# A change to a kernel

A Trainium2 kernel in raw Bass. Each change is traced through the code before it is run; then its result is given, and at the end why.

## The inputs

The reference program's inputs, by name, type and shape:

~~~text
L0_attn_x: float32 [2, 1024, 256]
L0_attn_Wq: float32 [256, 256]
L0_attn_Wk: float32 [256, 256]
L0_attn_Wv: float32 [256, 256]
L0_attn_Wo: float32 [256, 256]
L0_ffn_w_gate_up: float32 [2048, 256]
L0_ffn_w_down: float32 [256, 1024]
L1_attn_Wq: float32 [2048, 256]
L1_attn_Wk: float32 [512, 256]
L1_attn_Wv: float32 [512, 256]
L1_attn_Wo: float32 [256, 2048]
L1_attn_Wkc: float32 [32, 128]
L1_attn_Wgslc: float32 [16, 256]
L1_attn_Wgswa: float32 [16, 256]
L1_ffn_w_gate: float32 [1024, 256]
L1_ffn_w_up: float32 [1024, 256]
L1_ffn_w_down: float32 [256, 1024]
L2_attn_W_in: float32 [256, 4640]
L2_attn_b_in: float32 [4640]
L2_attn_conv_w: float32 [2560, 4]
L2_attn_conv_b: float32 [2560]
L2_attn_A_log: float32 [32]
L2_attn_D_param: float32 [32]
L2_attn_dt_bias: float32 [32]
L2_attn_norm_w: float32 [2048]
L2_attn_W_out: float32 [2048, 256]
L2_attn_b_out: float32 [256]
L2_attn_mup_vector: float32 [4640]
L2_ffn_w1: float32 [704, 256]
L2_ffn_w2: float32 [704, 256]
L2_ffn_w3: float32 [256, 704]
L3_attn_Ws: float32 [256, 32]
L3_attn_Wa: float32 [256, 32]
L3_attn_Wo: float32 [256, 256]
L3_attn_bo: float32 [256]
L3_ffn_router_w: float32 [256, 16]
L3_ffn_W1: float32 [16, 256, 512]
L3_ffn_W2: float32 [16, 512, 256]
~~~

## The kernel

This version passes the check below. Parts that the changes do not touch are left out, as marked.

~~~python
import numpy as np
from contextlib import ExitStack
import concourse.bass as bass
from concourse import mybir
F32 = mybir.dt.float32
U32 = mybir.dt.uint32
I32 = mybir.dt.int32
F32R = mybir.dt.float32r
ALU = mybir.AluOpType
ACT = mybir.ActivationFunctionType
AX = mybir.AxisListType
T = 2048
NT = 16
D = 256
NEG = -1.0e30
X0, XNT0, CONST0, WA0, WF0, WK0, EX0, END = 0, 4096, 8192, 9216, 22224, 28672, 52000, 53200
EW0 = END - 14 * 2048
R0 = END - 24832
SLOTS = (2 * T + 16 * 127) // 128
class Signal:
    def __init__(self, sem, base):
        self.sem, self.base = sem, base
class Waits:
    def __init__(self, engine):
        self.engine, self.had = engine, {}
    def wait_ge(self, signal, n):
        n = n + signal.base if n > 0 else 0
        if n > self.had.get(signal.sem.name, 0):
            self.had[signal.sem.name] = n
            self.engine.wait_ge(signal.sem, n)
class Slots:
    def __init__(self, n):
        self.n, self.at, self.freed = n, -1, [None] * n
    def take(self, name, count):
        self.at = (self.at + 1) % self.n
        before, self.freed[self.at] = self.freed[self.at], (name, count)
        return self.at, before
class Order:
    def __init__(self):
        self.steps, self.count, self.no = [], {}, {}
    def add(self, *step):
        n = self.count.get(step[0], 0)
        self.count[step[0]] = n + 1
        self.no[step] = n
        self.steps.append(step)
class Tally:
    def __init__(self):
        self.n, self.at = 0, {}
    def add(self, *key):
        self.n += 1
        self.at[key] = self.n
class Net:
    def __init__(self, nc, ctx, ins, outs):
        self.nc, self.ctx, self.ins, self.outs = nc, ctx, ins, outs
        with nc.sbuf_tensor("whole", [128, END], F32) as self.whole:
            pass
        self.front = ctx.enter_context(nc.sbuf_tensor("front", [128, R0], F32))
        with nc.sbuf_tensor("back", [128, END - R0], F32) as self.back:
            pass
        self.rounded = ctx.enter_context(nc.sbuf_tensor("rounded", [128, END - R0], F32R))
        self.PS = ctx.enter_context(nc.psum_tensor("ps", [128, 8, 512], F32))
# ... lines 62 to 66 left out
        self.ident = self.sb(CONST0, 128)
        self.mask = self.sb(CONST0 + 128, 128)
        self.ones = self.sb(CONST0 + 256, 128)
        self.eps = self.sb(CONST0 + 384, 1)
        self.misc = CONST0 + 400
    def flag(self, name, total):
        if name not in self.sems:
            self.sems[name] = self.ctx.enter_context(self.nc.semaphore(name))
            self.made[name] = 0
        base = self.made[name]
        self.made[name] += total
        return Signal(self.sems[name], base)
    def view(self, tensor, at, shape):
        n = int(np.prod(shape))
        assert 0 <= at and at + n <= tensor.shape[1]
        v = tensor[:, at:at + n]
        if len(shape) == 2:
            v = v.rearrange("p (a b) -> p a b", a=shape[0])
        elif len(shape) == 3:
            v = v.rearrange("p (a b c) -> p a b c", a=shape[0], b=shape[1])
        return v
    def sbr(self, at, *shape):
        return self.view(self.rounded, at - R0, shape)
    def sbw(self, at, *shape):
        return self.view(self.whole, at, shape)
    def sb(self, at, *shape):
        if at >= R0:
            return self.view(self.back, at - R0, shape)
        return self.view(self.front, at, shape)
# ... lines 96 to 100 left out
    def dve(self, e, w):
        pass
    def pool(self, e, w):
        pass
    def sp(self, e, w):
        pass
class Barrier(Stage):
    def __init__(self, net):
        self.all = net.flag("all_done", 4)
# ... lines 110 to 115 left out
    def dve(self, e, w):
        e.drain().then_inc(self.all.sem, 1)
        w.wait_ge(self.all, 4)
    def pool(self, e, w):
        e.drain().then_inc(self.all.sem, 1)
        w.wait_ge(self.all, 4)
    def sp(self, e, w):
        w.wait_ge(self.all, 4)
class Begin(Stage):
    def __init__(self, net):
        self.net = net
        self.x = net.flag("x_in", 16)
        self.blank = net.flag("blank", 2)
        self.const = net.flag("consts", 2)
# ... lines 130 to 133 left out
    def dve(self, e, w):
        w.wait_ge(self.const, 2)
        w.wait_ge(self.x, 16)
    def pool(self, e, w):
        k = self.net
        e.memset(k.ones, 1.0)
        e.memset(k.eps, 1e-5)
        e.memset(k.ident, 0.0).then_inc(self.blank.sem, 1)
        e.memset(k.mask, 0.0).then_inc(self.blank.sem, 1)
        w.wait_ge(self.blank, 2)
        e.affine_select(out=k.ident, in_=k.ident, compare_op=ALU.not_equal, fill=1.0, base=0, pattern=[[-1, 128]],
                        channel_multiplier=1).then_inc(self.const.sem, 1)
        e.affine_select(out=k.mask, in_=k.mask, compare_op=ALU.is_ge, fill=NEG, base=0, pattern=[[-1, 128]],
                        channel_multiplier=1).then_inc(self.const.sem, 1)
        w.wait_ge(self.const, 2)
# ... lines 149 to 157 stand in the diff
            e.dma_start(dst, self.net.ins[src]).then_inc(self.arrived.sem, 16)
class Norm(Stage):
    def __init__(self, net, XN=None, work=WK0):
        self.net, self.XN = net, XN
# ... lines 162 to 208 left out
class Ffn(Stage):
    def __init__(self, net, Wgu, Wd, load, work=WK0):
        self.net, self.Wgu, self.Wd, self.load = net, Wgu, Wd, load
        self.tmp = [net.sb(work + 512 * i, 512) for i in range(3)]
        self.H = [net.sb(work + 1536 + 4096 * i, 8, 512) for i in range(2)]
        self.order = Order()
        for tt in range(5):
# ... lines 216 to 227 left out
    def pe(self, e, w):
        PS, XNT = self.net.PS, self.net.XNT
        w.wait_ge(self.load.arrived, self.load.total)
        for step in self.order.steps:
# ... lines 232 to 261 left out
        X, PS = self.net.X, self.net.PS
        for step in self.order.steps:
# ... lines 264 to 277 left out
class Heads(Stage):
    def __init__(self, net, gates):
        self.net, self.gates = net, gates
        self.units = [(b, g, qt) for b in range(2) for g in range(4) for qt in range(8)]
        order = self.order = Order()
        order.add("v", 0)
        ready, rest, end = [], [], None
        for n, (b, g, qt) in enumerate(self.units):
# ... lines 286 to 313 left out
        bank = Slots(3)
        self.bank = {}
# ... lines 316 to 340 left out
        self.mk = s("a_masked", 256)
        self.mx = s("a_max", 256)
        self.ex = s("a_exp", 256)
        self.rc = s("a_recip", 256)
        self.rg = s("a_recip_gate", 256 if gates else 0)
        self.np = s("a_norm_pool", 192)
# ... lines 347 to 355 left out
        sb = net.sb
        self.Q = sb(WK0, 4, 1024)
        self.Kt = sb(WK0 + 4096, 1024)
        self.aT = sb(WK0 + 9216, 4, 1024)
        work = WK0 + (13568 if gates else 13312)
        self.P = [sb(work + 4096 * i, 4, 1024) for i in range(2)]
        self.PT = [sb(work + 8192 + 512 * i, 512) for i in range(3)]
# ... lines 363 to 371 left out
    def take(self, w, key):
        i, before = self.bank[key]
        if before:
            w.wait_ge(self.freed[before[0]], before[1])
        return self.net.PS[:, 4 + i, :]
# ... lines 377 to 380 left out
        qt = self.units[n][2]
# ... lines 382 to 387 left out
    def pe_turn(self, e, w, step):
        _, n, j = step
# ... lines 390 to 426 left out
    def dve_end(self, e, w, n, h):
# ... lines 428 to 436 left out
        if h == 3:
            w.wait_ge(self.rg if self.gates else self.rc, i + 1)
# ... lines 439 to 441 left out
    def pool_end(self, e, w, n, h):
        if h < 3:
            st, nk = self.st[n % 2], 128 * (self.units[n][2] + 1)
            w.wait_ge(self.rg if self.gates else self.rc, 4 * n + h + 1)
            r = 3 if self.gates else 2
            e.tensor_scalar(self.P[n % 2][:, h, :nk], self.P[n % 2][:, h, :nk], st[:, r, h:h + 1], 1.0, ALU.mult,
                            ALU.mult).then_inc(self.np.sem, 1)
    def dve_out(self, e, w, step):
        _, group, i = step
        m = self.order.no[step]
        x = self.net.X[:, (group // 4) * 8 + i:(group // 4) * 8 + i + 2, :]
# ... lines 453 to 490 stand in the diff
            at = [((i + 0.5) / len(l) * r, n, i) for n, (l, r) in enumerate(lists) for i in range(len(l))]
            for _, n, i in sorted(at):
                order.add(*lists[n][0][i])
        def proj(k):
            return [("proj", k, x, tt) for x in range(2) for tt in range(2)]
        def first(u):
            q = units[u][3]
            return [("s1", u, t, r, h) for t in range(4) for r in range(q + 1) for h in range(4)] + [("max", u), ("mt", u)]
        def second(u):
            out = []
# ... lines 501 to 508 stand in the diff
        order.add("kq", 1)
        for i in range(8):
            order.add("v", 0, i)
        merge((first(0), 1))
        for u in range(16):
            k = u // 4
            if u == 8:
                for i in range(8):
                    order.add("v", 1, i)
            lists = [(second(u), 1)]
# ... lines 519 to 541 stand in the diff
                for i in range(2):
                    self.slot[step + (i,)] = ring.take("d", step + (i,))
                    p.add(*step, i)
                    d.add(*step, i)
# ... lines 546 to 558 stand in the diff
                    d.add("less", step[1])
                d.add("high", step[1])
                d.add(*step)
# ... lines 562 to 607 stand in the diff
                _, k, x, tt = step
                tok = slice(k // 2 * 1024 + tt * 512, k // 2 * 1024 + tt * 512 + 512)
                c = slice(k % 2 * 128, k % 2 * 128 + 128)
                for i in range(2):
# ... lines 612 to 614 left out
                    t.then_inc(P.sem, 1)
            elif kind == "v":
                _, b, i = step
# ... lines 618 to 621 left out
                t.then_inc(P.sem, 1)
            elif kind == "s1":
                _, u, t4, r, h = step
                q = self.units[u][3]
# ... lines 626 to 637 stand in the diff
                t.then_inc(P.sem, 1)
            elif kind == "mt":
                u = step[1]
# ... lines 641 to 697 stand in the diff
        w.wait_ge(self.load.arrived, self.load.total)
        for i in range(2):
            e.activation(self.W[0][i], self.W[0][i], ACT.Copy, scale=0.25).then_inc(self.scaled.sem, 1)
        for step in self.order.steps:
            kind = step[0]
            if kind == "proj":
# ... lines 704 to 727 stand in the diff
                elif u > 0:
                    w.wait_ge(self.products, self.pn["pv", u - 1, self.blocks(u - 1) - 2 + j])
                e.activation(self.PT[j % 2][:, 2 * a:2 * a + 2, c:512], PS[:, 2 * a:2 * a + 2, c:512],
# ... lines 731 to 740 stand in the diff
        for step in self.order.steps:
            kind = step[0]
            if kind == "proj":
                _, k, x, tt = step
                o = slice(tt * 512, tt * 512 + 512)
                w.wait_ge(self.products, self.pn[step + (0,)])
                if x or k:
                    before = (k, 0, tt) if x else (k - 1, 1, tt)
                    w.wait_ge(self.pooled, self.gn[("proj", *before)])
                e.tensor_tensor(self.ra[tt], self.bank(step + (0,)), self.Tc[:, o], ALU.mult).then_inc(D.sem, 1)
                w.wait_ge(self.products, self.pn[step + (1,)])
                if (k, x, tt) != (0, 0, 0):
                    before = (k, x, 0) if tt else (k, 0, 1) if x else (k - 1, 1, 1)
                    w.wait_ge(self.pooled, self.gn[("turn", *before)])
                e.tensor_tensor(self.rb, self.bank(step + (1,)), self.Ts[:, o], ALU.mult).then_inc(D.sem, 1)
            elif kind == "s1":
                _, u, t, r, h = step
                n = min(512, 128 * (4 * self.units[u][3] + t + 1) - 512 * r)
                w.wait_ge(self.products, self.pn[step])
                if u > 1:
                    w.wait_ge(D, self.dn["max", u - 2])
                e.tensor_reduce(self.nm[u % 2][:, r, t, h:h + 1], self.bank(step)[:, 0:n], AX.X, ALU.max,
                                negate=True).then_inc(D.sem, 1)
            elif kind == "max":
                u = step[1]
                nm = self.nm[u % 2]
                q = self.units[u][3]
                w.wait_ge(D, self.dn["s1", u, 3, q, 3])
# ... lines 769 to 809 stand in the diff
                _, k, x, tt = step
                o = slice(tt * 512, tt * 512 + 512)
                w.wait_ge(self.results, self.dn[step + (1,)])
# ... lines 813 to 829 stand in the diff
                z = step[1]
                k, s = z // 2, z % 2
# ... lines 832 to 847 stand in the diff
        self.Wq = sb(WA0, 2, 2048)
        self.Wk, self.Wv = sb(WA0 + 4096, 2, 512), sb(WA0 + 5120, 2, 512)
        self.Wo = sb(WA0 + 6144, 16, 256)
        self.Tc, self.Ts = sb(WA0 + 10240, 1024), sb(WA0 + 11264, 1024)
        self.Wg = sb(WA0 + 12288, 2, 32)
        self.tmp = [sb(EX0 + 512 * i, 512) for i in range(2)]
        self.V = sb(WK0 + 5120, 8, 512)
        self.G = sb(WK0 + 13312, 16, 16)
        self.sg = sb(WK0 + 13568, 16, 32)
        self.scale = float(np.float32(1.0) / np.sqrt(np.float32(128.0)))
        self.load = Load(net, "w_attn", [(self.Wq, "l1_wq"), (self.Wk, "l1_wk"), (self.Wv, "l1_wv"),
                                         (self.Wo, "l1_wo"), (self.Tc, "l1_tc"), (self.Ts, "l1_ts"),
                                         (self.Wg, "l1_wg")])
    def plan(self, net):
        Heads.__init__(self, net, True)
    def pe(self, e, w):
        net, PS, XNT = self.net, self.net.PS, self.net.XNT
# ... lines 865 to 871 left out
        for step in self.order.steps:
# ... lines 873 to 881 left out
            elif kind == "proj":
                G = step[1]
# ... lines 884 to 895 left out
            elif kind == "score":
                _, n, h = step
# ... lines 898 to 902 left out
            elif kind == "mul":
                _, n, j = step
# ... lines 905 to 911 left out
            elif kind == "out":
                _, G, i = step
# ... lines 914 to 921 left out
        PS = self.net.PS
# ... lines 923 to 927 left out
        for step in self.order.steps:
# ... lines 929 to 948 left out
        PS = self.net.PS
        w.wait_ge(self.sig, 16)
        e.tensor_tensor(self.G, self.sg[:, :, 0:16], self.sg[:, :, 16:32], ALU.add).then_inc(self.gate.sem, 1)
        for step in self.order.steps:
# ... lines 953 to 976 left out
        for step in self.order.steps:
# ... lines 978 to 992 left out
    def __init__(self, net):
        self.net = net
        self.zero = net.sb(CONST0 + 784, 128)
        self.blank = net.flag("clear_blank", 1)
        self.done = net.flag("clear_done", 16)
    def pool(self, e, w):
        e.memset(self.zero, 0.0).then_inc(self.blank.sem, 1)
# ... lines 1000 to 1005 left out
        self.net = net
        sb, m = net.sb, net.misc
# ... lines 1008 to 1012 left out
        self.sel = [net.sbr(R0 + 128 * i, 128) for i in range(2)]
# ... lines 1014 to 1029 left out
        self.pair = net.sbr(EX0 + 1056, 64)
# ... lines 1031 to 1039 left out
        self.load = Load(net, "w_attn", [(self.Win, "l2_win"), (self.Wout, "l2_wout"), (self.vec, "l2_vec"),
                                         (self.dv, "l2_dt"), (self.bout, "l2_bout")])
class MambaBias(Stage):
    def __init__(self, net, mem):
        self.net, self.mem = net, mem
        self.read = net.flag("b_read", 1)
    def dve(self, e, w):
        m = self.mem
        w.wait_ge(m.load.arrived, m.load.total)
        e.tensor_tensor(m.bm, m.bin, m.mup, ALU.mult)
        e.drain().then_inc(self.read.sem, 1)
    def pool(self, e, w):
        net, m = self.net, self.mem
        for i in range(4):
            e.tensor_copy(m.ident4[:, i * 128:i * 128 + 128], net.ident)
        w.wait_ge(m.load.arrived, m.load.total)
        w.wait_ge(self.read, 1)
        for i in range(NT):
            e.tensor_tensor(net.X[:, i, :], net.X[:, i, :], m.bout, ALU.add)
class MambaSteps(Stage):
    def __init__(self, net, mem):
        self.net, self.m = net, mem
# ... lines 1062 to 1071 left out
        self.high = s("d_high", 4)
    def pe(self, e, w):
        net, m = self.net, self.m
# ... lines 1075 to 1088 left out
        net, m = self.net, self.m
# ... lines 1090 to 1095 left out
        rows = net.sb(WK0 + 12304, 2048)
# ... lines 1097 to 1101 left out
        net, m = self.net, self.m
# ... lines 1103 to 1157 left out
    def pool(self, e, w):
        m, ident = self.m, self.net.ident
        e.memset(m.mhalf, -0.5)
        e.tensor_tensor(m.pair, ident[:, 0:64], ident[:, 64:128], ALU.add)
        e.memset(m.RAW[:, :, 0:3], 0.0)
class MambaScan(Stage):
    def __init__(self, net, mem):
        self.net, self.m = net, mem
        order = self.order = Order()
# ... lines 1167 to 1204 left out
        self.pn, self.an, self.dn, self.gn = p.at, a.at, d.at, g.at
        ring_a, ring_b = Slots(2), Slots(3)
        self.slot = {}
        for step in order.steps:
# ... lines 1209 to 1256 left out
        self.products = net.flag("m_products", p.n)
        self.activations = net.flag("m_activations", a.n)
        self.results = net.flag("m_dve_results", d.n)
        self.pooled = net.flag("m_pool_results", g.n)
        self.crep = [net.flag("m_crep%d" % i, 64 * 16) for i in range(2)]
        self.w12 = net.flag("w_ffn", 16)
    A, B, S, Y = (0, 1), (2, 3, 4), 7, (5, 6)
# ... lines 1264 to 1269 left out
    def take(self, w, key, banks):
        i, before = self.slot[key]
        if before:
            engine, freed = before
            if engine == "a":
                w.wait_ge(self.activations, self.an[freed])
            else:
                w.wait_ge(self.results, self.dn[freed])
        return self.net.PS[:, banks[i], :]
    def bank(self, key, banks):
        return self.net.PS[:, banks[self.slot[key][0]], :]
    def pe(self, e, w):
        net, m, P = self.net, self.m, self.products
        ident, XNT = net.ident, net.XNT
        S = net.PS[:, self.S, 0:256].rearrange("p (c d) -> p c d", c=4)
        for step in self.order.steps:
# ... lines 1286 to 1390 left out
        net, m, A = self.net, self.m, self.activations
        for step in self.order.steps:
# ... lines 1393 to 1433 left out
    def dve(self, e, w):
        net, m, D = self.net, self.m, self.results
        S = net.PS[:, self.S, 0:256].rearrange("p (c d) -> p c d", c=4)
        for step in self.order.steps:
# ... lines 1438 to 1532 left out
        net, m, G = self.net, self.m, self.pooled
        for step in self.order.steps:
# ... lines 1535 to 1573 left out
        for step in self.order.steps:
# ... lines 1575 to 1590 left out
        self.net, self.m, self.scan = net, mem, scan
# ... lines 1592 to 1596 left out
        self.high = net.flag("q_high", 8)
        self.sum = net.flag("q_sum", 3)
# ... lines 1599 to 1601 left out
        self.low = net.flag("q_low", 3)
# ... lines 1603 to 1614 left out
        net, m, st = self.net, self.m, self.st
# ... lines 1616 to 1632 left out
    def pool(self, e, w):
        for i in range(8):
            tt, k = i // 2, i % 2
            tok = slice(tt * 512, tt * 512 + 512)
            w.wait_ge(self.high, i + 1)
            e.tensor_tensor(self.XL[:, k, tok], self.net.XNT[:, k, tok], self.XH[:, k, tok], ALU.subtract)
# ... lines 1639 to 1641 left out
    def __init__(self, net, q, work=WA0):
        self.net, self.q = net, q
# ... lines 1644 to 1646 left out
        self.order = Order()
        for tt in range(5):
# ... lines 1649 to 1659 left out
    def rows(f):
        return 64 if f == 5 else 128
    def pe(self, e, w):
        PS, q = self.net.PS, self.q
        XP = (q.XH, q.XL)
        for step in self.order.steps:
# ... lines 1666 to 1703 left out
        X, PS = self.net.X, self.net.PS
        for step in self.order.steps:
# ... lines 1706 to 1719 left out
    def pool(self, e, w):
        for n in range(24):
            tt, f = n // 6, n % 6
            r = self.rows(f)
            w.wait_ge(self.hi, n + 1)
            w.wait_ge(self.d, 2 * (tt - 1))
            e.tensor_tensor(self.H[tt % 2][:r, 1, f, :], self.prod[n % 3][:r, :], self.H[tt % 2][:r, 0, f, :],
                            ALU.subtract).then_inc(self.lo.sem, 1)
class Memory3:
    def __init__(self, net):
        sb = net.sb
        P0 = WA0
        self.Wsa = sb(P0, 2, 64)
        self.Wo = sb(P0 + 128, 2, 256)
# ... lines 1734 to 1744 left out
        self.load = Load(net, "w_attn", [(self.Wsa, "l3_wsa"), (self.Wo, "l3_wo"), (self.bo, "l3_bo"),
                                         (self.Wr, "l3_wr")])
# ... lines 1747 to 1749 left out
    def __init__(self, net, first, last, signal=None):
        self.net, self.first, self.last = net, first, last
        self.arrived = signal or net.flag("w_experts", 32 * 16)
        self.after = None
# ... lines 1754 to 1761 left out
    def __init__(self, net, mem):
        self.net, self.m = net, mem
        self.read = net.flag("b_read", 1)
    def dve(self, e, w):
        e.drain().then_inc(self.read.sem, 1)
    def pool(self, e, w):
        X = self.net.X
        w.wait_ge(self.m.load.arrived, self.m.load.total)
        w.wait_ge(self.read, 1)
        for i in range(NT):
            e.tensor_tensor(X[:, i, :], X[:, i, :], self.m.bo, ALU.add)
class Router(Stage):
    def __init__(self, net, mem, clear):
        self.net, self.m, self.clear = net, mem, clear
        MW, sb = mem.MW, net.sb
        self.tables = [sb(MW + 256 * i, 16, 16) for i in range(6)]
        self.base = sb(MW + 1536, 17, 16)
# ... lines 1779 to 1787 left out
        self.blank = s("r_blank", 1)
# ... lines 1789 to 1804 left out
        net, m = self.net, self.m
        PS = net.PS
# ... lines 1807 to 2055 left out
    def pool(self, e, w):
        m = self.m
        if self.b == 1:
            for i in range(NT):
                for n in range(2):
                    e.indirect_dma_start(m.YT[:, n, i, :], None, self.net.yg,
                                         m.row(n, i)).then_inc(self.got[i // 4].sem, 16)
# ... lines 2063 to 2156 left out
class Stored(Stage):
    def __init__(self, net, experts):
        self.x = experts
    def pool(self, e, w):
        for i in range(3):
            w.wait_ge(self.x.out[i], 16 * len(range(i, SLOTS, 3)))
class End(Stage):
    def __init__(self, net):
        self.net = net
        self.out = net.flag("out", 16)
    def sp(self, e, w):
        e.dma_start(self.net.outs["out"], self.net.X).then_inc(self.out.sem, 16)
        w.wait_ge(self.out, 16)
def stages(net):
# ... lines 2171 to 2180 stand in the diff
    out += [clear, h.load, f, Norm(net), Barrier(net)]
    h.plan(net)
    out += [h, Barrier(net), Ffn(net, Wgu, Wd, f), Barrier(net)]
    m = Mamba(net)
# ... lines 2185 to 2198 left out
def build(nc, ins, outs):
    with ExitStack() as ctx:
# ... lines 2201 to 2204 left out
        def _(e):
# ... lines 2206 to 2209 left out
        def _(e):
# ... lines 2211 to 2214 left out
        def _(e):
# ... lines 2216 to 2219 left out
        def _(e):
# ... lines 2221 to 2224 left out
        def _(e):
# ... lines 2226 to 2228 left out
def kmajor(w):
    k, n = w.shape
    return np.ascontiguousarray(w.reshape(k // 128, 128, n).transpose(1, 0, 2))
# ... lines 2232 to 2235 left out
def layout(i):
    a = {}
    a["x"] = np.ascontiguousarray(i["L0_attn_x"].reshape(16, 128, 256).transpose(1, 0, 2))
    h = np.arange(16)[:, None] * 16
    turned = (h + np.concatenate([np.arange(8, 16), np.arange(8)])[None]).ravel()
    a["l0_wq"] = kmajor(i["L0_attn_Wq"].T)
    a["l0_wqs"] = kmajor(i["L0_attn_Wq"].T[:, turned])
# ... lines 2243 to 2251 stand in the diff
    a["l0_wgu"] = kmajor(i["L0_ffn_w_gate_up"].T)
    a["l0_wd"] = kmajor(i["L0_ffn_w_down"].T)
    a["l1_wq"] = kmajor(i["L1_attn_Wq"].T)
    a["l1_wk"] = kmajor(i["L1_attn_Wk"].T)
# ... lines 2256 to 2284 left out
def kernel(**inputs):
# ... lines 2286 to 2290 left out
    ins = {k: nc.dram_tensor(k, v.shape, mybir.dt.from_np(v.dtype), kind="ExternalInput").ap()
           for k, v in arrays.items()}
    outs = {"out": nc.dram_tensor("out", (128, 16, 256), F32, kind="ExternalOutput").ap()}
# ... lines 2294 to 2296 left out
~~~

## The check

Each version is built for the chip and then run in the instruction-level simulator with its race detector on. The run must end, and the outputs must be finite and agree with the reference within bounds. A version can fail by a data race, a semaphore race, a deadlock, NaN or inf, wrong values, a read of memory that it has not written, or a refusal by the build. The simulator fills memory that was never written with NaN and refuses most reads of bytes that still belong to an earlier tile. The race detector takes semaphore waits and drains, with what follows from them, as order. Queue order serves between TensorE's matmuls and transposes, except in the row-tile case below; on another engine it does not order a compute instruction's write after an earlier compute instruction's read, whatever the distance. It also counts as data races, when nothing orders them, two engines on one PSUM bank and 32-partition quadrant, reads included; two matmuls from different row tiles of one tiling mode into one bank and quadrant; and two Pool instructions in which different Q7 cores both read or both write the same 16 partitions, the cores being counted from each operand's start partition. A wait on an engine's compute instruction covers its earlier compute instructions. Most reads of SBUF or PSUM bytes last written under another tensor's name are refused, padding included.

## Change 1, to the kernel above

~~~diff
--- before.py
+++ after.py
@@ -149,9 +149,9 @@
     def sp(self, e, w):
         e.dma_start(self.net.X, self.net.ins["x"]).then_inc(self.x.sem, 16)
 class Load(Stage):
-    def __init__(self, net, name, pairs):
+    def __init__(self, net, name, pairs, more=0):
         self.net, self.pairs = net, pairs
-        self.total = 16 * len(pairs)
+        self.total = 16 * (len(pairs) + more)
         self.arrived = net.flag(name, self.total)
     def sp(self, e, w):
         for dst, src in self.pairs:
@@ -453,38 +453,58 @@
         w.wait_ge(self.ou, m + 1)
         e.tensor_tensor(x, x, self.net.PS[:, 4 + self.bank[step][0], :].rearrange("p (a b) -> p a b", a=2),
                         ALU.add).then_inc(self.ox.sem, 1)
+class Zeros0(Stage):
+    def __init__(self, net, heads):
+        self.net, self.h = net, heads
+        self.blank = net.flag("z_blank", 1)
+        self.done = net.flag("z_done", 1)
+    def dve(self, e, w):
+        e.memset(self.h.KS.bitcast(F32), 0.0).then_inc(self.blank.sem, 1)
+        w.wait_ge(self.blank, 1)
+        for i in range(4):
+            e.memset(self.h.KS[32 * i:32 * i + 2, :, i, :].bitcast(F32), 1.0)
+    def pool(self, e, w):
+        net, h = self.net, self.h
+        e.memset(h.V, 0.0)
+        e.memset(h.M.bitcast(F32), 0.0)
+        e.tensor_copy(h.identr, net.ident)
+        e.tensor_copy(h.maskr, net.mask)
+        for i in range(4):
+            e.memset(h.QS[:, i // 2, 2 * (i % 2):2 * (i % 2) + 2, :].bitcast(F32), 0.0)
+        e.drain().then_inc(self.done.sem, 1)
+        w.wait_ge(self.done, 1)
+        e.memset(h.V[:, :, 0:272].rearrange("p j (h c) -> p j h c", h=16)[:, :, :, 16:17], 1.0)
 class Heads0(Stage):
     def __init__(self, net):
         self.net = net
         sb, sbr = net.sb, net.sbr
         self.W = [[sb(WA0 + 512 * (2 * i + j), 2, 256) for j in range(2)] for i in range(2)]
         self.Wv = sb(WA0 + 2048, 2, 256)
-        self.Wo = sb(WA0 + 2560, 4, 256)
-        self.Tc, self.Ts = (sb(WA0 + 3584 + 1024 * i, 1024) for i in range(2))
-        self.aT = sb(WA0 + 5632, 4, 1024)
-        self.Os = [sb(WA0 + 9728 + 512 * i, 512) for i in range(2)]
-        self.rc = sb(WA0 + 10752, 512)
-        self.ra = [sb(WA0 + 11264 + 512 * i, 512) for i in range(2)]
-        self.rb = sb(WA0 + 12288, 512)
+        self.Wo = sb(WA0 + 2560, 2, 256)
+        self.Tc, self.Ts = (sb(WA0 + 3072 + 1024 * i, 1024) for i in range(2))
+        self.Wd = sb(WA0 + 3072, 8, 256)
+        self.a = sb(WA0 + 5120, 8, 256)
+        self.aT = sb(WA0 + 7168, 2, 2, 128)
+        self.Os = [sb(WA0 + 7680 + 512 * i, 512) for i in range(2)]
+        self.ra = [sb(WA0 + 8704 + 512 * i, 512) for i in range(2)]
+        self.rb = sb(WA0 + 9728, 512)
+        self.V = sb(WA0 + 10240, 8, 288)
+        self.rc = sb(WA0 + 12544, 4, 4)
+        self.low = [sb(WF0 + 4096 + 1024 * i, 1024) for i in range(2)]
         self.nm = [sb(net.misc + 32 * i, 2, 4, 4) for i in range(2)]
         at = WK0
-        self.QS = [sbr(at + 4096 * i, 2, 1024) for i in range(2)]
-        self.KS = [sbr(at + 4096 * i + 2048, 2, 1024) for i in range(2)]
-        self.half = [[sbr(at + 8192 + 1024 * (2 * i + j), 1024) for j in range(2)] for i in range(2)]
-        self.plain = [sbr(at + 4096 * i, 2, 2, 1024).bitcast(F32) for i in range(2)]
-        self.source = [[x.bitcast(F32) for x in pair] for pair in self.half]
-        self.MT = [sbr(at + 12288 + 512 * i, 512) for i in range(2)]
-        self.M = sbr(at + 13312, 4, 128)
-        self.Mf = self.M.bitcast(F32)
-        self.V = sb(at + 13824, 8, 16, 32)
-        self.PT = [sb(at + 17920 + 2048 * i, 4, 512) for i in range(2)]
-        at += 22016
-        self.identr, self.maskr, self.maskt, self.onesr = (sbr(at + 128 * i, 128) for i in range(4))
-        self.sel, self.mk = sb(at + 512, 128), sb(at + 640, 128)
+        self.QS = net.view(net.rounded, at - R0, (8, 1024)).rearrange("p (s h) t -> p s h t", s=2)
+        self.KS = net.view(net.rounded, at + 8192 - R0, (8, 1024)).rearrange("p (s h) t -> p s h t", s=2)
+        self.high = [sbr(at + 16384 + 1024 * i, 1024) for i in range(2)]
+        self.M = sbr(at + 18432, 4, 4, 32)
+        self.identr, self.maskr = (sbr(at + 18944 + 128 * i, 128) for i in range(2))
+        self.work = at + 19200
+        self.PT = [sb(at + 19200 + 2048 * i, 4, 512) for i in range(2)]
         self.load = Load(net, "w_attn", [(self.W[0][0], "l0_wq"), (self.W[0][1], "l0_wqs"), (self.W[1][0], "l0_wk"),
                                          (self.W[1][1], "l0_wks"), (self.Wv, "l0_wv"), (self.Wo, "l0_wo"),
                                          (self.Tc, "l0_tc"), (self.Ts, "l0_ts")])
-    def plan(self, net):
+    def plan(self, net, ffn):
+        self.ffn = ffn
         order = self.order = Order()
         units = self.units = [(b, G, z, q) for b in range(2) for G in range(2) for z, q in ((0, 0), (0, 1), (1, 1), (1, 0))]
         def merge(*lists):
@@ -501,8 +521,8 @@
             for j in range(self.blocks(u)):
                 out += [("s2", u, j, 0)] + [("pv", u, j - 1)] * (j > 0) + [("s2", u, j, 1)]
             return out + [("pv", u, j), ("o", u)]
-        def tail(u):
-            return [("sum", u), ("fin", u)]
+        def outs(b):
+            return [(kind, b, i) for i in (0, 2, 4, 6) for kind in ("at", "out")]
         for s in proj(0):
             order.add(*s)
         order.add("kq", 0)
@@ -519,23 +539,23 @@
             if u < 15:
                 lists.append((first(u + 1), 0.85))
             if u > 0:
-                lists.append((tail(u - 1), 0.6))
+                lists.append(([("ot", u - 1)], 0.6))
             if k < 3 and u % 4 in (1, 2):
                 lists.append((proj(k + 1)[2 * (u % 4) - 2:2 * (u % 4)], 0.9))
             if u == 8:
-                lists.append(([("out", 0, i) for i in (0, 2, 4, 6)], 1.6))
+                lists.append((outs(0), 1.6))
             merge(*lists)
             if k < 3 and u % 4 == 2:
                 order.add("kq", 2 * k + 2)
             if k < 3 and u % 4 == 3:
                 order.add("kq", 2 * k + 3)
-        for s in tail(15) + [("out", 1, i) for i in (0, 2, 4, 6)]:
+        order.add("ot", 15)
+        for s in outs(1):
             order.add(*s)
         p, a, d, g = Tally(), Tally(), Tally(), Tally()
         self.pn, self.an, self.dn, self.gn = p.at, a.at, d.at, g.at
         ring = Slots(3)
         self.slot = {}
-        g.add("zeros")
         for step in order.steps:
             kind = step[0]
             if kind == "proj":
@@ -546,13 +566,23 @@
                 a.add(*step)
                 g.add("turn", *step[1:])
                 g.add(*step)
-            elif kind in ("v", "mt"):
+            elif kind in ("v", "at"):
                 self.slot[step] = ring.take("a", step)
                 p.add(*step)
                 a.add(*step)
-            elif kind in ("s1", "sum", "out"):
+            elif kind == "mt":
+                self.slot[step] = ring.take("ad", step)
+                p.add(*step)
+                a.add(*step)
+                d.add(*step)
+            elif kind in ("s1", "out"):
                 self.slot[step] = ring.take("d", step)
                 p.add(*step)
+                d.add(*step)
+            elif kind == "ot":
+                self.slot[step] = ring.take("d", step)
+                p.add(*step)
+                d.add("recip", step[1])
                 d.add(*step)
             elif kind == "max":
                 if units[step[1]][3]:
@@ -562,46 +592,44 @@
             elif kind == "s2":
                 p.add(*step)
                 a.add(*step)
+                if self.cut(*step[1:3]) is not None:
+                    g.add(*step)
             elif kind == "pv":
                 p.add(*step)
             elif kind == "o":
                 a.add(*step)
-            elif kind == "fin":
-                g.add(*step)
         self.products = net.flag("a_products", p.n)
         self.activations = net.flag("a_activations", a.n)
         self.results = net.flag("a_dve_results", d.n)
         self.pooled = net.flag("a_pool_results", g.n)
-        self.moved = [net.flag("a_set%d" % i, 4 * 32 * 16) for i in range(2)]
+        self.moved = [net.flag("a_set%d" % i, 4 * 36 * 16) for i in range(2)]
         self.scaled = net.flag("a_wq_scaled", 2)
     def blocks(self, u):
         return 4 * self.units[u][3] + 4
-    @staticmethod
-    def first_of(z):
-        return z // 2 * 4 + z % 2 * 2
-    def set_of(self, u):
-        return u // 2
+    def cut(self, u, j):
+        c = j - 4 * self.units[u][3]
+        return None if c < 0 else c * 128
+    def begin(self, u, j):
+        return self.cut(u, j) or 0
     def take(self, w, key):
         i, before = self.slot[key]
         if before:
-            if before[0] == "a":
+            if "a" in before[0]:
                 w.wait_ge(self.activations, self.an[before[1]])
-            else:
+            if "d" in before[0]:
                 w.wait_ge(self.results, self.dn[before[1]])
         return self.net.PS[:, 5 + i, :]
     def bank(self, key):
         return self.net.PS[:, 5 + self.slot[key][0], :]
-    @staticmethod
-    def rows(h):
-        return slice(64 * (h % 2) + 32 * (h // 2), 64 * (h % 2) + 32 * (h // 2) + 32)
     def wait_set(self, w, u):
-        z = self.set_of(u)
-        w.wait_ge(self.moved[z % 2], 512 * (z // 2 + 1))
+        z = u // 2
+        w.wait_ge(self.moved[z % 2], 576 * (z // 2 + 1))
+    def last(self, kind, u):
+        return (kind, u, self.blocks(u) - 1) + ((1,) if kind == "s2" else ())
     def pe(self, e, w):
         net, PS, XNT, P = self.net, self.net.PS, self.net.XNT, self.products
         w.wait_ge(self.load.arrived, self.load.total)
         w.wait_ge(self.scaled, 2)
-        w.wait_ge(self.pooled, self.gn["zeros",])
         for step in self.order.steps:
             kind = step[0]
             if kind == "proj":
@@ -626,12 +654,11 @@
                 nk = 128 * (4 * q + t4 + 1)
                 n = min(512, nk - 512 * r)
                 last = 512 * r + n == nk
-                f = slice(64 * (h % 2), 64 * (h % 2) + 64)
-                s = self.set_of(u) % 2
+                s = u // 2 % 2
+                qt = slice((4 * q + t4) * 128, (4 * q + t4) * 128 + 128)
                 o = self.take(w, step)
                 self.wait_set(w, u)
-                qt = slice((4 * q + t4) * 128, (4 * q + t4) * 128 + 128)
-                t = e.matmul(o[:, 0:n], self.QS[s][f, h // 2, qt], self.KS[s][f, h // 2, 512 * r:512 * r + n], start=True,
+                t = e.matmul(o[:, 0:n], self.QS[:, s, h, qt], self.KS[:, s, h, 512 * r:512 * r + n], start=True,
                              stop=not last, skip_group_check=True)
                 if last:
                     t = e.matmul(o[:, n - 128:n], self.identr, self.maskr, start=False, stop=True, skip_group_check=True)
@@ -641,57 +668,64 @@
                 o = self.take(w, step)
                 w.wait_ge(self.results, self.dn["max", u])
                 for i in range(4):
-                    t = e.transpose(o[:, i * 128:i * 128 + 128], self.Mf[:, i, :], net.ident)
+                    t = e.transpose(o[:, i * 128:i * 128 + 128],
+                                    self.M[:, i].rearrange("p h c -> p (h c)").bitcast(F32), net.ident)
                 t.then_inc(P.sem, 1)
             elif kind == "s2":
                 _, u, j, a = step
                 q = self.units[u][3]
-                s = self.set_of(u) % 2
-                c = max(0, j - 4 * q) * 128
+                s = u // 2 % 2
+                c = self.begin(u, j)
                 if j > 0:
                     w.wait_ge(self.activations, self.an["s2", u, j - 1, a])
                 elif u > 0:
                     w.wait_ge(self.activations, self.an["s2", u - 1, self.blocks(u - 1) - 1, a])
                 w.wait_ge(self.activations, self.an["mt", u])
+                w.wait_ge(self.results, self.dn["mt", u])
                 for h in (2 * a, 2 * a + 1):
-                    f = slice(64 * (h % 2), 64 * (h % 2) + 64)
-                    e.matmul(PS[:, h, c:512], self.KS[s][f, a, j * 128:j * 128 + 128],
-                             self.QS[s][f, a, q * 512 + c:q * 512 + 512], start=True, stop=False, skip_group_check=True)
-                for h in (2 * a, 2 * a + 1):
-                    f = self.rows(h)
-                    t = e.matmul(PS[:, h, c:512], self.onesr[f, :], self.MT[u % 2][f, c:512], start=False,
-                                 stop=j < 4 * q, skip_group_check=True)
-                if j >= 4 * q:
-                    for h in (2 * a, 2 * a + 1):
-                        t = e.matmul(PS[:, h, c:c + 128], self.identr, self.maskt, start=False, stop=True,
-                                     skip_group_check=True)
+                    t = e.matmul(PS[:, h, c:512], self.KS[:, s, h, j * 128:j * 128 + 128],
+                                 self.QS[:, s, h, q * 512 + c:q * 512 + 512], start=True, stop=True)
                 t.then_inc(P.sem, 1)
             elif kind == "pv":
                 _, u, j = step
                 b, G, z, q = self.units[u]
-                c = max(0, j - 4 * q) * 128
-                w.wait_ge(self.activations, self.an["s2", u, j, 1])
+                c = self.begin(u, j)
+                if self.cut(u, j) is None:
+                    w.wait_ge(self.activations, self.an["s2", u, j, 1])
+                else:
+                    w.wait_ge(self.pooled, self.gn["s2", u, j, 1])
                 w.wait_ge(self.activations, self.an["v", b, 7])
                 if u > 0:
                     w.wait_ge(self.activations, self.an["o", u - 1])
                 for h in range(4):
-                    t = e.matmul(PS[32 * h:32 * h + 32, 4, c:512], self.V[:, j, 8 * G + 4 * z + h, :],
-                                 self.PT[j % 2][:, h, c:512], start=(j == 0), stop=(j == self.blocks(u) - 1),
-                                 skip_group_check=True)
+                    v = 17 * (8 * G + 4 * z + h)
+                    t = e.matmul(PS[32 * h:32 * h + 32, 4, c:512], self.V[:, j, v:v + 32], self.PT[j % 2][:, h, c:512],
+                                 start=(j == 0), stop=(j == self.blocks(u) - 1), skip_group_check=True)
                 t.then_inc(P.sem, 1)
-            elif kind == "sum":
+            elif kind == "ot":
                 u = step[1]
                 o = self.take(w, step)
                 w.wait_ge(self.activations, self.an["o", u])
-                e.matmul(o, self.sel, self.Os[u % 2], start=True, stop=True).then_inc(P.sem, 1)
+                for i in range(4):
+                    t = e.transpose(o[:, i * 128:i * 128 + 128], self.Os[u % 2][:, i * 128:i * 128 + 128], net.ident)
+                t.then_inc(P.sem, 1)
+            elif kind == "at":
+                _, b, i = step
+                o = self.take(w, step)
+                w.wait_ge(self.results, self.dn["ot", 8 * b + 7])
+                for j in range(2):
+                    for k in range(2):
+                        c = (2 * j + k) * 128
+                        t = e.transpose(o[:, c:c + 128], self.a[:, i + j, k * 128:k * 128 + 128], net.ident)
+                t.then_inc(P.sem, 1)
             elif kind == "out":
                 _, b, i = step
                 o = self.take(w, step)
-                w.wait_ge(self.pooled, self.gn["fin", 8 * b + 7])
+                w.wait_ge(self.activations, self.an["at", b, i])
                 for j in range(2):
-                    for k in range(4):
-                        t = e.matmul(o[:, j * 256:j * 256 + 256], self.aT[:, k, (i + j) * 128:(i + j) * 128 + 128],
-                                     self.Wo[:, k, :], start=(k == 0), stop=(k == 3))
+                    for k in range(2):
+                        t = e.matmul(o[:, j * 256:j * 256 + 256], self.aT[:, j, k, :], self.Wo[:, k, :], start=(k == 0),
+                                     stop=(k == 1))
                 t.then_inc(P.sem, 1)
     def act(self, e, w):
         PS, A = self.net.PS, self.activations
@@ -704,24 +738,26 @@
                 _, k, x, tt = step
                 w.wait_ge(self.pooled, self.gn["turn", k, x, tt])
                 if k > 0:
-                    w.wait_ge(self.moved[1], 512 * k)
-                e.activation(self.half[x][0][:, tt * 512:tt * 512 + 512], self.ra[tt], ACT.Copy).then_inc(A.sem, 1)
+                    w.wait_ge(self.moved[1], 576 * k)
+                e.activation(self.high[x][:, tt * 512:tt * 512 + 512], self.ra[tt], ACT.Copy).then_inc(A.sem, 1)
             elif kind == "v":
                 _, b, i = step
                 w.wait_ge(self.products, self.pn[step])
                 if b > 0:
-                    w.wait_ge(self.products, self.pn["pv", 7, self.blocks(7) - 1])
-                e.activation(self.V[:, i, :, 0:16], self.bank(step)[:, 0:256].rearrange("p (h d) -> p h d", h=16),
-                             ACT.Copy).then_inc(A.sem, 1)
+                    w.wait_ge(self.products, self.pn[self.last("pv", 7)])
+                e.activation(self.V[:, i, 0:272].rearrange("p (h c) -> p h c", h=16)[:, :, 0:16],
+                             self.bank(step)[:, 0:256].rearrange("p (h d) -> p h d", h=16), ACT.Copy).then_inc(A.sem, 1)
             elif kind == "mt":
                 u = step[1]
+                q = self.units[u][3]
                 w.wait_ge(self.products, self.pn[step])
-                if u > 1:
-                    w.wait_ge(self.products, self.pn["s2", u - 2, self.blocks(u - 2) - 1, 1])
-                e.activation(self.MT[u % 2], self.bank(step), ACT.Copy).then_inc(A.sem, 1)
+                for h in range(2):
+                    t = e.activation(self.QS[32 * h:32 * h + 2, u // 2 % 2, h, q * 512:q * 512 + 512],
+                                     self.bank(step)[32 * h:32 * h + 2, :], ACT.Copy)
+                t.then_inc(A.sem, 1)
             elif kind == "s2":
                 _, u, j, a = step
-                c = max(0, j - 4 * self.units[u][3]) * 128
+                c = self.begin(u, j)
                 w.wait_ge(self.products, self.pn[step])
                 if j > 1:
                     w.wait_ge(self.products, self.pn["pv", u, j - 2])
@@ -731,10 +767,16 @@
                              ACT.Exp).then_inc(A.sem, 1)
             elif kind == "o":
                 u = step[1]
-                w.wait_ge(self.products, self.pn["pv", u, self.blocks(u) - 1])
+                w.wait_ge(self.products, self.pn[self.last("pv", u)])
                 if u > 1:
-                    w.wait_ge(self.pooled, self.gn["fin", u - 2])
+                    w.wait_ge(self.products, self.pn["ot", u - 2])
                 e.activation(self.Os[u % 2], PS[:, 4, :], ACT.Copy).then_inc(A.sem, 1)
+            elif kind == "at":
+                _, b, i = step
+                w.wait_ge(self.products, self.pn[step])
+                if (b, i) != (0, 0):
+                    w.wait_ge(self.products, self.pn[("out", b, i - 2) if i else ("out", 0, 6)])
+                e.activation(self.aT.rearrange("p j k c -> p (j k c)"), self.bank(step), ACT.Copy).then_inc(A.sem, 1)
     def dve(self, e, w):
         D, X = self.results, self.net.X
         w.wait_ge(self.load.arrived, self.load.total)
@@ -769,41 +811,41 @@
                 if q:
                     e.tensor_tensor(nm[:, 0], nm[:, 0], nm[:, 1], ALU.min).then_inc(D.sem, 1)
                     w.wait_ge(D, self.dn["less", u])
-                w.wait_ge(self.pooled, self.gn["zeros",])
                 if u > 0:
                     w.wait_ge(self.products, self.pn["mt", u - 1])
-                m = self.M.rearrange("p t (e a c) -> p t a e c", e=2, a=2)
-                n = nm[:, 0].rearrange("p t (a e) -> p t a e", a=2)
-                e.tensor_copy(m[:, :, :, :, 0], n).then_inc(D.sem, 1)
+                e.tensor_copy(self.M[:, :, :, 0], nm[:, 0]).then_inc(D.sem, 1)
                 w.wait_ge(D, self.dn["high", u])
-                e.tensor_tensor(m[:, :, :, :, 1], n, m[:, :, :, :, 0], ALU.subtract).then_inc(D.sem, 1)
-            elif kind == "sum":
+                e.tensor_tensor(self.M[:, :, :, 1], nm[:, 0], self.M[:, :, :, 0], ALU.subtract).then_inc(D.sem, 1)
+            elif kind == "mt":
                 u = step[1]
+                q = self.units[u][3]
+                w.wait_ge(self.products, self.pn[step])
+                for h in range(2, 4):
+                    t = e.tensor_copy(self.QS[32 * h:32 * h + 2, u // 2 % 2, h, q * 512:q * 512 + 512],
+                                      self.bank(step)[32 * h:32 * h + 2, :])
+                t.then_inc(D.sem, 1)
+            elif kind == "ot":
+                u = step[1]
+                b, G, z, q = self.units[u]
+                o = self.bank(step).rearrange("p (t h c) -> p t h c", t=4, h=4)
                 w.wait_ge(self.products, self.pn[step])
                 if u > 0:
-                    w.wait_ge(self.pooled, self.gn["fin", u - 1])
-                e.reciprocal(self.rc, self.bank(step)).then_inc(D.sem, 1)
+                    w.wait_ge(D, self.dn["ot", u - 1])
+                e.reciprocal(self.rc, o[:, :, :, 16]).then_inc(D.sem, 1)
+                w.wait_ge(D, self.dn["recip", u])
+                if b > 0:
+                    w.wait_ge(self.products, self.pn["at", 0, 6])
+                c = 64 * (2 * G + z)
+                e.tensor_tensor(self.a[:, 4 * q:4 * q + 4, c:c + 64].rearrange("p t (h d) -> p t h d", h=4),
+                                o[:, :, :, 0:16], self.rc.unsqueeze(3).broadcast_to([128, 4, 4, 16]),
+                                ALU.mult).then_inc(D.sem, 1)
             elif kind == "out":
                 _, b, i = step
                 x = X[:, b * 8 + i:b * 8 + i + 2, :]
                 w.wait_ge(self.products, self.pn[step])
                 e.tensor_tensor(x, x, self.bank(step).rearrange("p (a b) -> p a b", a=2), ALU.add).then_inc(D.sem, 1)
     def pool(self, e, w):
-        net, G = self.net, self.pooled
-        e.memset(self.V[:, :, :, 16:17], 1.0)
-        e.memset(self.V[:, :, :, 17:32], 0.0)
-        e.memset(self.Mf, 0.0)
-        e.tensor_copy(self.identr, net.ident)
-        e.tensor_copy(self.maskr, net.mask)
-        e.tensor_copy(self.onesr, net.ones)
-        e.tensor_copy(self.sel.rearrange("p (a b) -> p a b", a=4), net.ident[:, 16:128:32].unsqueeze(2).broadcast_to(
-            [128, 4, 32]))
-        e.memset(self.mk, 0.0)
-        e.drain()
-        e.affine_select(out=self.mk, in_=self.mk, compare_op=ALU.is_ge, fill=NEG, base=0, pattern=[[1, 128]],
-                        channel_multiplier=-1)
-        e.drain()
-        e.tensor_copy(self.maskt, self.mk).then_inc(G.sem, 1)
+        G = self.pooled
         for step in self.order.steps:
             kind = step[0]
             if kind == "proj":
@@ -813,17 +855,15 @@
                 e.tensor_tensor(self.ra[tt], self.ra[tt], self.rb, ALU.add).then_inc(G.sem, 1)
                 w.wait_ge(self.activations, self.an[step])
                 if k > 0:
-                    w.wait_ge(self.moved[1], 512 * k)
-                e.tensor_tensor(self.half[x][1][:, o], self.ra[tt], self.half[x][0][:, o],
-                                ALU.subtract).then_inc(G.sem, 1)
-            elif kind == "fin":
-                u = step[1]
-                b, gh, z, q = self.units[u]
-                w.wait_ge(self.results, self.dn["sum", u])
-                if b > 0:
-                    w.wait_ge(self.products, self.pn["out", 0, 6])
-                e.tensor_tensor(self.aT[:, 2 * gh + z, q * 512:q * 512 + 512], self.Os[u % 2], self.rc,
-                                ALU.mult).then_inc(G.sem, 1)
+                    w.wait_ge(self.moved[1], 576 * k)
+                e.tensor_tensor(self.low[x][:, o], self.ra[tt], self.high[x][:, o], ALU.subtract).then_inc(G.sem, 1)
+            elif kind == "s2" and self.cut(*step[1:3]) is not None:
+                _, u, j, a = step
+                c = self.cut(u, j)
+                p = self.PT[j % 2][:, 2 * a:2 * a + 2, c:c + 128]
+                w.wait_ge(self.activations, self.an[step])
+                e.affine_select(out=p, in_=p, compare_op=ALU.is_ge, fill=0.0, base=0, pattern=[[0, 2], [1, 128]],
+                                channel_multiplier=-1).then_inc(G.sem, 1)
     def sp(self, e, w):
         for step in self.order.steps:
             if step[0] == "kq":
@@ -832,16 +872,19 @@
                 w.wait_ge(self.pooled, self.gn["proj", k, 1, 1])
                 w.wait_ge(self.activations, self.an["proj", k, 1, 1])
                 if z > 1:
-                    u = self.first_of(z - 2) + 1
-                    w.wait_ge(self.products, self.pn["s2", u, self.blocks(u) - 1, 1])
+                    w.wait_ge(self.products, self.pn[self.last("s2", 2 * z - 3)])
                 for h in range(4):
                     f = slice(16 * (4 * s + h), 16 * (4 * s + h) + 16)
+                    q, k = (x[:, s, h, :].bitcast(F32) for x in (self.QS, self.KS))
+                    high = [x.bitcast(F32) for x in self.high]
                     for i in range(4):
-                        r = slice(64 * (h % 2) + 16 * i, 64 * (h % 2) + 16 * i + 16)
-                        e.dma_start(self.plain[s][r, 0, h // 2, :],
-                                    self.source[0][i // 2][f, :]).then_inc(self.moved[s].sem, 16)
-                        e.dma_start(self.plain[s][r, 1, h // 2, :],
-                                    self.source[1][i % 2][f, :]).then_inc(self.moved[s].sem, 16)
+                        r = slice((64 if h < 2 else 0) + 16 * i, (64 if h < 2 else 0) + 16 * i + 16)
+                        e.dma_start(q[r, :], (high[0], self.low[0])[i // 2][f, :]).then_inc(self.moved[s].sem, 16)
+                        e.dma_start(k[r, :], (high[1], self.low[1])[i % 2][f, :]).then_inc(self.moved[s].sem, 16)
+                    e.dma_start(q[32 * h:32 * h + 2, :], q[32 * h + 2:32 * h + 4, :]).then_inc(self.moved[s].sem, 16)
+            elif step == ("ot", 13):
+                w.wait_ge(self.results, self.dn["proj", 3, 1, 1, 1])
+                e.dma_start(self.Wd, self.net.ins["l0_wd"]).then_inc(self.ffn.arrived.sem, 16)
 class Heads1(Heads):
     def __init__(self, net):
         sb = net.sb
@@ -2171,10 +2214,10 @@
     out = [Begin(net)]
     h = Heads0(net)
     Wgu, Wd = net.sb(WF0, 2, 2048), net.sb(WF0 + 4096, 8, 256)
-    f = Load(net, "w_ffn", [(Wgu, "l0_wgu"), (Wd, "l0_wd")])
-    out += [h.load, f, Norm(net), Barrier(net)]
-    h.plan(net)
-    out += [h, Barrier(net), Ffn(net, Wgu, Wd, f), Barrier(net)]
+    f = Load(net, "w_ffn", [(Wgu, "l0_wgu")], 1)
+    out += [h.load, f, Zeros0(net, h), Norm(net, work=h.work), Barrier(net)]
+    h.plan(net, f)
+    out += [h, Barrier(net), Ffn(net, Wgu, h.Wd, f), Barrier(net)]
     clear = Clear(net)
     h = Heads1(net)
     f = Load(net, "w_ffn", [(Wgu, "l1_wgu"), (Wd, "l1_wd")])
@@ -2243,9 +2286,7 @@
     a["l0_wk"] = kmajor(i["L0_attn_Wk"].T)
     a["l0_wks"] = kmajor(i["L0_attn_Wk"].T[:, turned])
     a["l0_wv"] = kmajor(i["L0_attn_Wv"].T)
-    wo = np.zeros((16, 32, 256), np.float32)
-    wo[:, :16, :] = i["L0_attn_Wo"].T.reshape(16, 16, 256)
-    a["l0_wo"] = kmajor(wo.reshape(512, 256))
+    a["l0_wo"] = kmajor(i["L0_attn_Wo"].T)
     c, s = rope(1024, 16)
     a["l0_tc"] = np.tile(np.concatenate([c, c]), (8, 1))
     a["l0_ts"] = np.tile(np.concatenate([-s, s]), (8, 1))
~~~

### Trace

1. Hunks in order.
- `Load` gains `more`, which raises the total only.
- `Zeros0` is new. DVE blanks KS and writes ones rows. Pool blanks V, M and QS, copies identr and maskr, then writes V's ones column.
- `Heads0.__init__` has a new layout: `Wd` over Tc/Ts, `a`, a small `aT`, V of 8x288, `low` at WF0+4096, QS/KS of 128 rows per head, PT at WK0+19200.
- The order: `tail` becomes `("ot", u)`, and `outs(b)` now alternates `at` and `out`.
- The tallies: `mt` is freed by ACT and DVE, `ot` counts `recip` too, and diagonal `s2` counts on Pool.
- `moved` goes to 36 DMAs per set.
- PE: s1, mt, s2, pv, ot, at and out are rewritten. ACT: high, V, mt, o and at. DVE: max, mt and ot. Pool: low and a causal select. SP: the reset DMA and the late Wd load.
- `stages` and `layout` are adapted.

2. Layout, in fp32 columns. WA0 = 9216. V is at 10240 and has 2304 columns, so it ends at 12544. `rc` adds 16, so it ends at 12560, absolute 21776, below WF0 = 22224. Wgu covers 22224 to 26320. `low` covers 26320 to 28368, and R0 = 53200 - 24832 = 28368, so `low` lies wholly in `front`. QS, KS and `high` follow WK0 = 28672; PT ends at 28672 + 19200 + 4096 = 51968, below EX0. Norm's use of `work` at 47872 is in left-out lines, so nothing rests on it.

3. Who writes the new operands first? KS: `e.memset(self.h.KS.bitcast(F32), 0.0)` increments `blank`, DVE waits on it, then it writes ones at rows 32i and 32i+1 of head i. V: zeros, then a drain with `done` and a wait, then ones. QS, M, identr and maskr are blanked or copied on Pool. The `Barrier` after Norm closes all of these against PE.

4. Score arithmetic. For h < 2 the data rows are 64 to 127 and the max rows are 0-1 or 32-33. For h = 2, 3 the data rows are 0 to 63 and the max rows are 64-65 or 96-97. These do not overlap. Does a stale max survive into a later set's s1? The ninth DMA per head copies the zero rows `q[32 * h + 2:32 * h + 4, :]` over the max rows. The count is 4 heads x 9 x 16 = 576, which agrees with `576 * (z // 2 + 1)`. For z = 2 the SP wait is on the last s2 of unit 1, the last unit of set 0. Closed.

5. mt: ACT reads rows 0-1 and 32-33 of the bank, while DVE reads rows 64-65 and 96-97. Is that a bank conflict? The Trainium skill's PSUM page makes a collision a matter of bank and 32-partition quadrant, and these quadrants differ. The key `"ad"` makes the next `take` wait on both engines. s2 waits on both `an["mt", u]` and `dn["mt", u]`.

6. Causal select: Pool waits on the ACT exp, then edits `p` in place where query minus key is below 0. pv waits on `gn["s2", u, j, 1]` for diagonal blocks. Pool touches SBUF only. ACT's next write of that PT half waits for pv j - 2, which follows the select. For pv, head 15 takes V columns 255 to 286, inside 288, and column 16 of each slice is the one. Closed.

7. ot: four transposes fill one 512-column bank, viewed as t, h, c = 4, 4, 32. The reciprocal takes c = 16, and the multiply has one PSUM input. The write to `a` at 64(2G + z) gives head 8G + 4z + h. The shapes hold.

8. Now the issue order around u = 8. `merge` sorts by `(i + 0.5) / len(l) * r`. The lists are second(8) at 1, first(9) at 0.85, then `lists.append(([("ot", u - 1)], 0.6))`, which is ot 7, and `lists.append((outs(0), 1.6))`. Here k = 2 and u % 4 = 0, so no proj list joins.

9. Positions: ot 7 has one element, giving 0.5 / 1 x 0.6 = 0.3. `outs(0)` has 8 elements, so at(0, 0) is at 0.5 / 8 x 1.6 = 0.1, out(0, 0) at 1.5 / 8 x 1.6 = 0.3, and at(0, 2) at 0.5. So at(0, 0) is placed before ot 7.

10. Does at(0, 0) need ot 7? PE runs `w.wait_ge(self.results, self.dn["ot", 8 * b + 7])`; with b = 0 that is `dn["ot", 7]`. The count is reached only after DVE's ot 7 multiply, since the tally follows the same order and ot 7 comes after at(0, 0) in it. DVE's ot 7 first waits on `self.pn[step]` of `self.products`, the increment of the PE transposes of ot 7. Those stand behind at(0, 0) on the PE queue, whose wait has not passed. PE waits for DVE, and DVE for a later PE instruction.

11. Can anything else raise `results` to that number? Only D increments in `dve` do, and DVE takes the steps in order. Its earlier steps add exactly the smaller numbers. `Waits` drops a wait for a positive count only if an equal or larger one has been made on that engine. PE's earlier waits on `results` (max, mt, and `d`-freed ring slots) name steps that were placed earlier, so they are smaller. The wait is really issued.

12. Did the old order have the same cycle? There `tail(7)` put `sum` at 0.5 / 2 x 0.6 = 0.15, and the first of four outs stood at 0.5 / 4 x 1.6 = 0.2. The PE sum therefore came before the wait on `fin`. Shortening the tail to one step and doubling `outs` to eight reversed this.

13. Remaining places. For b = 1, `order.add("ot", 15)` stands before `outs(1)`, so that end is sound. aT is reused only after out(b, i - 2). The Wd load waits on `dn["proj", 3, 1, 1, 1]`, the last read of Ts, and Tc's reads precede it on DVE. `f.total` is 32, matching Wgu plus the late Wd. No race or illegal operand appears in the printed lines before u = 8.

14. Weighing: the cycle at at(0, 0) and ot 7 is fixed by the order list and met on every schedule. The other new accesses close. The forecast is that PE stalls during unit 8 and the run never ends.

Verdict before the run: it deadlocks (chance of passing: 3 in 100).

### Result

The version deadlocked.

~~~text
DeadlockException: Deadlock detected!
simulate(): machine quiescent with 72 timeline(s) still parked — deadlock:
  core 0 I-14369: parked on SemWait { wait: SyncWait { sync_type: semaphore, id: 116, ant_name: Some("a_products"), wait_mode: sem_ge_imm, wait_value: Some(414), wait_reg: None }, receive_overhead_ns: 8 }
  core 0 I-17750: parked on SemWait { wait: SyncWait { sync_type: semaphore, id: 116, ant_name: Some("a_products"), wait_mode: sem_ge_imm, wait_value: Some(415), wait_reg: None }, receive_overhead_ns: 7 }
[cut]
~~~

## Trying a fix

Step 10 found this cycle. Recounted, `a_products` 414 is PE's `at(0, 0)` and 415 the next `s1` of unit 9; ot 7 would be 426. The cut message names no engine, but 414 fits ACT's wait and 415 DVE's. Ot 7 must precede every `at(0, i)`; one merged list guarantees that.

~~~diff
--- before.py
+++ after.py
@@ -544,5 +544,5 @@
                 lists.append((proj(k + 1)[2 * (u % 4) - 2:2 * (u % 4)], 0.9))
             if u == 8:
-                lists.append((outs(0), 1.6))
+                lists[-1] = (lists[-1][0] + outs(0), 1.6)
             merge(*lists)
             if k < 3 and u % 4 == 2:
~~~

At u = 8 the last list is ot 7's, since no proj list joins. Joined with `outs(0)` it has nine steps: ot 7 at 0.089, at(0, 0) at 0.267, out(0, 6) at 1.511. `merge` keeps a list's own order, so the cycle is gone, and the tallies follow the new order. Ot 8 still comes after at(0, 6). A hidden second fault in units 8 to 15, or in left-out lines, is the remaining risk, and a modest one. Chance of passing: 83 in 100.

The patched version passed the check.

The run confirms that the order of `("ot", 7)` and `outs(0)` was the fault and that no second one lay behind it in the simulator; the patched version was not run on a chip. The patch cures the cycle and keeps the whole change. It gives up the separate weight of ot 7, whose key falls from 0.3 to 0.089, and it moves the steps of `outs(0)` somewhat later: at(0, 0) goes from 0.1 to 0.267 and out(0, 6) from 1.5 to 1.511. At the other end, `order.add("ot", 15)` already precedes `outs(1)`, so nothing more needs mending.

## Why change 1 failed

The deciding rule comes from the code: each engine's instructions are emitted in the one `order`, and PE stops at its wait. A chip would hang too: the Trainium skill's overview page gives each engine its own instruction stream, synchronised only through semaphores, and its PSUM page says matmuls complete in program order.

The trace in hindsight. The forecast of a deadlock was right, and steps 9 and 10 decided it. Step 12 explains why the kernel before the change escaped: its `sum`, the PE step that `fin` needs, preceded the first `out`. `fin` itself had 0.45, after it, but ran on Pool, which PE's wait did not hold up.

Step 2 sets Norm's work area aside as left-out lines. The patched version settles, in the simulator, that it and the other new layout do no harm there.

To carry over. When a change alters the length or weight of lists merged by fractional position into one shared issue order, recompute the keys and check that no wait depends, directly or through the waits and queue order of other engines, on an instruction that stands behind that wait on its own engine.
